# A change to a kernel

A Trainium2 kernel in raw Bass. Each change is traced through the code before it is run; then its result is given, and at the end why.

## The inputs

From the reference program:

~~~python
kernel_name = 'mk_decoder_postln_d1_seqx_r8_2cd312'
~~~

The reference program's inputs, by name, type and shape:

~~~text
x: float32 [16, 256, 128]
ctx_768: float32 [16, 64, 96]
mask_BxS_bk0: bool [16, 256]
L0_attn_Wq: float32 [128, 128]
L0_attn_bq: float32 [128]
L0_attn_Wk: float32 [128, 128]
L0_attn_bk: float32 [128]
L0_attn_Wv: float32 [128, 128]
L0_attn_bv: float32 [128]
L0_attn_gamma: float32 [128]
L0_attn_beta: float32 [128]
L0_xattn_Wq: float32 [128, 128]
L0_xattn_Wkv: float32 [256, 96]
L0_ffn_ln1_w: float32 [2, 128]
L0_ffn_ln1_b: float32 [2, 128]
L0_ffn_ln2_w: float32 [2, 128]
L0_ffn_ln2_b: float32 [2, 128]
L0_ffn_wq: float32 [2, 128, 128]
L0_ffn_wk: float32 [2, 128, 128]
L0_ffn_wv: float32 [2, 128, 128]
L0_ffn_wo: float32 [2, 128, 128]
L0_ffn_bq: float32 [2, 128]
L0_ffn_bk: float32 [2, 128]
L0_ffn_bv: float32 [2, 128]
L0_ffn_bo: float32 [2, 128]
L0_ffn_gate_w: float32 [2, 128, 8]
L0_ffn_gate_b: float32 [2, 8]
L0_ffn_e_w1: float32 [2, 8, 128, 512]
L0_ffn_e_b1: float32 [2, 8, 512]
L0_ffn_e_w2: float32 [2, 8, 512, 128]
L0_ffn_e_b2: float32 [2, 8, 128]
~~~

## The kernel

This version passes the check below. Parts that the changes do not touch are left out, as marked.

~~~python
from contextlib import ExitStack
import numpy as np
import concourse.bass as bass
from concourse import mybir
ALU = mybir.AluOpType
ACT = mybir.ActivationFunctionType
AX = mybir.AxisListType
F32 = mybir.dt.float32
F32R = mybir.dt.float32r
U8 = mybir.dt.uint8
U32 = mybir.dt.uint32
P = 128
B = 16
T = 256
NT = T // P
C = 128
H = 16
DH = C // H
S4 = 4
TC = 64
CC = 96
E = 8
FF = 512
FC = FF // P
K2 = 2
TILES = (K2 * B * T + E * (T - 1)) // T
BIAS_ROWS = (("a_bk", C), ("a_bv", C), ("l0_bv", C), ("l0_bo", C), ("l1_bv", C), ("l1_bo", C), ("m0_b2", E * C))
M0_B2 = sum(width for _, width in BIAS_ROWS[:-1])
WIN = 3
HROWS = WIN * DH
MROW = S4 * HROWS
MREND = MROW + 8
PASSES = B // 2
SCALE = float(DH) ** -0.5
BIG = float(2 ** 32)
HIDE = -1.0e30
LANES = 3
RING = 12
class AT:
    fetch = -29
    prepare = -23
    normalise = -21
    transpose = -19
    project = -16
    split = -15
    spread = -14
    stack = -8
    values_in = {"self": 2, "ffn": 2, "ctx": 0}
ROUNDS = {"self": 12, "ffn": 12, "ctx": 4}
SLOTS = {"self": 12, "ffn": 12, "ctx": 7}
ATTEND = {"self": 17, "ffn": 17, "ctx": 10}
PV_LAG = 2
OUTPUT_SLOTS = {"self": 11, "ffn": 5, "ctx": 7}
PV_GROUPS = {"self": (1, 1, 1, 1, 2, 2, 3, 3, 3, 3, 4, 4), "ctx": (1, 1, 2, 2)}
PV_GROUPS["ffn"] = PV_GROUPS["self"]
SCORE_ROUNDS = [(s, t, u) for s in range(S4) for t, u in ((0, None), (1, 0), (1, 1))]
class Unit:
    def __init__(self, kind, wq, wk, wv, wo=None, bq=None, bk=None, bk2=None, bv2=None, bo2=None, ln_w=None, ln_b=None):
        self.kind, self.n, self.attend, self.groups = kind, ROUNDS[kind], ATTEND[kind], PV_GROUPS[kind]
        self.outputs = self.attend + self.n + PV_LAG
        self.wq, self.wk, self.wv, self.wo = wq, wk, wv, wo
        self.bq, self.bk, self.bk2, self.bv2, self.bo2 = bq, bk, bk2, bv2, bo2
        self.ln_w, self.ln_b = ln_w, ln_b
class Signal:
    def __init__(self, sem, units, per=1):
        self.sem, self.before, total = sem, [], 0
        for unit in units:
            self.before.append(total)
            total += per if isinstance(per, int) else per.get(unit.kind, 0)
    def at(self, g, n=1):
        return self.before[g] + n
class LaneSignal:
    def __init__(self, sems, units, per):
        self.sems, self.value, totals = sems, [], [0] * len(sems)
        for g, unit in enumerate(units):
            totals[g % len(sems)] += 16 * (per if isinstance(per, int) else per.get(unit.kind, 0))
            self.value.append(totals[g % len(sems)])
    def sem(self, g):
        return self.sems[g % len(self.sems)]
    def at(self, g):
        return self.value[g]
class Bank:
    def __init__(self, tensor):
        self.tensor, self.sem, self.value = tensor, None, 0
    def take(self, pe):
        if self.sem is not None:
            pe.wait_ge(self.sem, self.value)
    def until(self, sem, value):
        self.sem, self.value = sem, value
# ... lines 90 to 102 left out
def rest(slots):
    for _ in range(slots):
        yield
def decoder(nc, ins, out):
    top = ExitStack()
    with top:
        def semaphore(name):
            return top.enter_context(nc.semaphore(name))
        def const(name, shape, dtype=F32):
            return top.enter_context(nc.sbuf_tensor(name, shape, dtype))
        sem_setup_dma, sem_late_dma = semaphore("setup_loaded"), semaphore("late_weights_loaded")
        sem_setup, sem_setup_pool, sem_rows_cleared = (semaphore(n) for n in ("setup_step", "setup_pool_step", "rows_cleared"))
        banks = [top.enter_context(nc.psum_tensor(n, [P, 512], F32))
                 for n in ("scores0", "scores1", "scores2", "weights0", "weights1", "values", "tokens", "mixed")]
        score_banks, weight_banks, OB, tokens, mixed = banks[0:3], banks[3:5], banks[5], banks[6], banks[7]
        scratch_x2 = [nc.dram_tensor(f"scratch_x2_{n}", [PASSES, P, NT, C], F32).ap() for n in range(2)]
        scratch_a = [nc.dram_tensor(f"scratch_a_{n}", [PASSES, P, NT, C], F32).ap() for n in range(2)]
        scratch_b = [nc.dram_tensor(f"scratch_b_{n}", [PASSES, P, NT, C], F32).ap() for n in range(2)]
        scratch_x1 = nc.dram_tensor("scratch_x1", [B, P, NT, C], F32).ap()
        windows = [nc.dram_tensor(f"windows{n}", [S4, WIN, DH * S4, 2 * T], F32).ap() for n in range(2)]
        routed_rows = nc.dram_tensor("routed_rows", [E * B * T + T, C], F32).ap()
        expert_rows = nc.dram_tensor("expert_rows", [TILES * T, C], F32).ap()
# ... lines 125 to 131 left out
        pads = const("pads", [P, B, NT])
        keeps = const("keeps", [P, B, NT])
        keybias = const("keybias", [P, B, NT])
        ctxT = const("ctxT", [CC, B, 2, TC])
        K = [const(f"keys{n}", [P, H, T], F32R) for n in range(LANES)]
        Q = [const(f"queries{n}", [P, S4, T], F32R) for n in range(LANES)]
        V = [const(f"v{n}", [P, NT, H, 32]) for n in range(LANES)]
        VX = [const(f"ctx_v{n}", [P, H // 2, 32]) for n in range(LANES)]
        probs = const("probs", [P, RING, 512])
        W = const("parts", [P, 4, 2 * T], F32R)
        QK = const("queries_keys_taken", [P, 2 * T])
        srcT = [const(f"srcT{n}", [P, T]) for n in range(LANES)]
        keeprows = [const(f"keeprows{n}", [P, T], F32R) for n in range(2)]
        xin = [const(f"xin{n}", [P, NT, C]) for n in range(LANES)]
        resid = [const(f"resid{n}", [P, NT, C]) for n in range(LANES)]
        tok = [const(f"tok{n}", [P, NT, C]) for n in range(2)]
# ... lines 148 to 150 left out
        O = [const(f"o{n}", [P, 512]) for n in range(2)]
        AO = [const(f"ao{n}", [P, NT, C]) for n in range(2)]
# ... lines 153 to 227 left out
        pool_step = semaphore("pool_step")
        ones_row = const("ones_row", [1, P])
        def ones_against_maxima(dve, n, heads=S4):
            for a in range(heads):
                i = dve.tensor_scalar(K[n][MROW:MREND, 4 * a:4 * a + 4, :],
                                      max_rows[MROW:MREND, 0:1, None].to_broadcast([MREND - MROW, S4, T]),
                                      max_rows[MROW:MREND, 1 + a:2 + a], None, ALU.mult)
            return i
        setup_ctx = ExitStack()
        with setup_ctx, nc.Block() as block:
            hide_image = setup_ctx.enter_context(nc.sbuf_tensor("hide_image", [P, P], F32))
            max_row_part = setup_ctx.enter_context(nc.sbuf_tensor("max_row_part", [P, S4, 2], F32))
            @block.sync
            def _(sp):
                for dst, src in early:
                    sp.dma_start(dst, src).then_inc(sem_setup_dma, 16)
# ... lines 244 to 286 left out
            def _(dve):
                for n in range(LANES):
                    dve.memset(K[n][:].bitcast(F32), 0.0)
                dve.memset(ones2[:].bitcast(F32), 1.0)
                dve.memset(max_rows[:, 0:1], 1.0)
                dve.wait_ge(sem_setup_pool, 4)
                dve.tensor_copy(hide[:], hide_image[:])
                dve.tensor_copy(ident_r[:], ident[:])
                dve.tensor_reduce(max_rows[:, 1:1 + S4], max_row_part[:], AX.X, ALU.add).then_inc(sem_setup, 1)
                dve.wait_ge(sem_setup, 1)
        with nc.Block() as block:
            @block.sync
            def _(sp):
                sp.wait_ge(sem_setup, 3)
                sp.dma_start(row_parts[1:2, :].bitcast(F32), low_rows.bitcast(F32)).then_inc(sem_setup_dma, 16)
                sp.wait_ge(sem_setup_dma, 16 * (len(early) + 1))
# ... lines 303 to 316 left out
        units = [Unit("self", w["a_wq"], w["a_wk"], w["a_wv"], bq=w["a_bq"], bk2=w["a_bk_parts"], bv2=w["a_bv_parts"])] * B
# ... lines 318 to 323 left out
        for g, U in enumerate(units):
            at = first_slot[g - 1] + units[g - 1].n + (3 if units[g - 1].kind == "ctx" else 0) if g % (3 * B) else 0
            if g % (3 * B):
                last = units[g - 1]
                at = max(at, first_slot[g - 1] + last.attend + last.n - U.attend,
                         first_slot[g - 1] + last.outputs + OUTPUT_SLOTS[last.kind] - U.outputs - 2)
            if g % (3 * B) >= LANES:
                before = units[g - LANES]
                at = max(at, first_slot[g - LANES] + before.attend + before.n - 1 - AT.stack)
            first_slot.append(at)
        def signal(name, per=1):
            return Signal(semaphore(name), units, per)
        def transfers(name, lanes_of, per):
            return LaneSignal([semaphore(f"{name}{n}") for n in range(lanes_of)], units, per)
        fetched, resid_loaded, stored = transfers("fetched", LANES, 1), transfers("resid_loaded", LANES, 1), transfers("stored", 2, 1)
        windows_stored, stacked = transfers("windows_stored", 2, S4), transfers("stacked", LANES, S4 + 1)
        maxrows_placed = transfers("maxrows_placed", LANES, S4)
        tok_ready, transposed, src_ready = signal("tok_ready"), signal("transposed"), signal("src_ready")
        projected, qk_taken = signal("projected"), signal("qk_taken")
        high_ready, split_ready, high_copied = signal("high_ready"), signal("split_ready"), signal("high_copied")
        values_projected, values_taken = signal("values_projected"), signal("values_taken")
        scores_ready, max_taken = signal("scores_ready", ROUNDS), signal("max_taken", ROUNDS)
        maxparts_ready, maxT_ready, maxrows_taken = signal("maxparts_ready"), signal("maxT_ready"), signal("maxrows_taken")
        st_ready, exp_done = signal("st_ready", ROUNDS), signal("exp_done", ROUNDS)
        masked = signal("masked", {"self": 12, "ffn": 12})
        pv_done = signal("pv_done", {kind: groups[-1] for kind, groups in PV_GROUPS.items()})
        o_taken, oT_ready, ao_ready = signal("o_taken"), signal("oT_ready"), signal("ao_ready")
        aoT_ready, aoT_taken, y_ready = (signal(n, {"ffn": 1}) for n in ("aoT_ready", "aoT_taken", "y_ready"))
        res_ready = signal("res_ready")
        norm_var = {"pre": signal("pre_var", {"ffn": 1}), "post": signal("post_var", {"self": 1}),
                    "last": signal("last_var", {"self": 1, "ctx": 1})}
        norm_rstd = {"pre": signal("pre_rstd", {"ffn": 1}), "post": signal("post_rstd", {"self": 1}),
                     "last": signal("last_rstd", {"self": 1, "ctx": 1})}
        norm_var["route"], norm_rstd["route"] = signal("route_var", {"ffn": 1}), signal("route_rstd", {"ffn": 1})
        def by_sequence(name, lanes_of=0, per=1):
            if lanes_of:
                return LaneSignal([semaphore(f"{name}{n}") for n in range(lanes_of)], [None] * B, per)
            return Signal(semaphore(name), [None] * B, per)
        routed_ready, route_transposed, route_src = (by_sequence(n) for n in ("routed_ready", "route_transposed", "route_src"))
        logits_ready, gap_ready, gate_ready = (by_sequence(n) for n in ("route_logits_ready", "route_gap_ready", "route_gate_ready"))
        mask_ready, ranks_ready, ranks_taken = (by_sequence(n) for n in ("route_mask_ready", "route_ranks_ready", "route_ranks_taken"))
        slots_ready, scattered = by_sequence("slots_ready"), by_sequence("scattered", 2, NT * K2)
        gathered_ready, combined = by_sequence("gathered_ready", LANES, NT * K2), by_sequence("combined")
        combined_stored = by_sequence("combined_stored", 2)
        dve_step = semaphore("dve_step")
        dve_steps = [0]
        round_read = [pv_done.at(g, n) for g, U in enumerate(units) for n in U.groups]
        relaid = [stage * B + n for stage in (1, 2) for n in range(LANES)]
        keys_relaid = semaphore("keys_relaid")
        def ctx_keys(g):
            flat = K[g % LANES][:, 0:S4, :].rearrange("p h t -> p (h t)")
            return flat.rearrange("p (s a k) -> p s a k", s=S4, a=S4)
        def routes(g):
            return 2 * B <= g < 3 * B
        def step(instruction):
            dve_steps[0] += 1
            instruction.then_inc(dve_step, 1)
        def settle(dve):
            dve.wait_ge(dve_step, dve_steps[0])
        def source(g):
            seq, stage = g % B, g // B
            pair = (seq % 2, seq // 2)
            if stage == 0:
                return ins["x"][seq].rearrange("(n t) c -> t n c", t=P), None
            if stage == 1:
                return scratch_x1[seq], g - B
            if stage == 2:
                return scratch_x2[pair[0]][pair[1]], g - B
            return scratch_a[pair[0]][pair[1]], g - B
        def target(g):
            seq, stage = g % B, g // B
            if stage == 0:
                return scratch_x1[seq]
            return (scratch_x2 if stage == 1 else scratch_a)[seq % 2][seq // 2]
        def sp_fetch(sp, g):
            src, by = source(g)
            if g >= LANES:
                sp.wait_ge(tok_ready.sem, tok_ready.at(g - LANES))
            if g - LANES >= 3 * B:
                sp.wait_ge(combined_stored.sem(g % B - LANES), combined_stored.at(g % B - LANES))
            if by is not None:
                sp.wait_ge(stored.sem(by), stored.at(by))
            sp.dma_start(xin[g % LANES][:], src).then_inc(fetched.sem(g), 16)
            yield
        def sp_spread(sp, g):
            n = T + TC if units[g].kind == "ctx" else 2 * T
            sp.wait_ge(split_ready.sem, split_ready.at(g))
            sp.wait_ge(high_copied.sem, high_copied.at(g))
            if g >= 2:
                sp.wait_ge(stacked.sem(g - 2), stacked.at(g - 2))
            for a in range(S4):
                sp.dma_start(windows[g % 2][a].rearrange("w r t -> r w t")[:, :, 0:n],
                             W[32 * a:32 * a + 32, 0:WIN, 0:n].bitcast(F32)).then_inc(windows_stored.sem(g), 16)
            yield
        def sp_stack(sp, g):
            n = TC if units[g].kind == "ctx" else T
            sp.wait_ge(windows_stored.sem(g), windows_stored.at(g))
            if g >= LANES:
                sp.wait_ge(st_ready.sem, st_ready.at(g - LANES, units[g - LANES].n))
            if g in relaid:
                sp.wait_ge(keys_relaid, relaid.index(g) + 1)
            src = windows[g % 2].rearrange("a w (d s) t -> (a w d) s t", s=S4)
            sp.dma_start(Q[g % LANES][0:MROW].bitcast(F32), src[:, :, 0:T]).then_inc(stacked.sem(g), 16)
            for a in range(S4):
                rows = slice(a * HROWS, (a + 1) * HROWS)
                keys = ctx_keys(g)[rows, :, a, :] if units[g].kind == "ctx" else K[g % LANES][rows, S4 * a:S4 * a + S4, :]
                sp.dma_start(keys.bitcast(F32), src[rows, :, T:T + n]).then_inc(stacked.sem(g), 16)
            yield
        def sp_maxrows(sp, g):
            sp.wait_ge(maxrows_taken.sem, maxrows_taken.at(g))
            for s in range(S4):
                sp.dma_start(Q[g % LANES][MROW:MREND, s, :].bitcast(F32),
                             M8[g % 2][8 * s:8 * s + 8, :].bitcast(F32)).then_inc(maxrows_placed.sem(g), 16)
            yield
        def sp_resid(sp, g):
            src, by = source(g)
            if g >= LANES:
                sp.wait_ge(res_ready.sem, res_ready.at(g - LANES))
            if g >= 3 * B:
                src = scratch_b[g % 2][g % B // 2]
                sp.wait_ge(combined_stored.sem(g % B), combined_stored.at(g % B))
            sp.dma_start(resid[g % LANES][:], src).then_inc(resid_loaded.sem(g), 16)
            yield
        def sp_store(sp, g):
            sp.wait_ge(res_ready.sem, res_ready.at(g))
            sp.dma_start(target(g), res[g % 2][:]).then_inc(stored.sem(g), 16)
            yield
        def sp_combined(sp, g):
            q = g % B
            sp.wait_ge(combined.sem, combined.at(q))
            sp.dma_start(scratch_b[q % 2][q // 2], xin[g % LANES][:]).then_inc(combined_stored.sem(q), 16)
            yield
        def sp_clear(sp):
            rows = routed_rows[0:E * B * T].rearrange("(i p n) c -> i p (n c)", p=P, n=4)
            for n in range(E * B * T // 512):
                sp.dma_start(rows[n], zeros[:]).then_inc(sem_rows_cleared, 16)
                yield from rest(2)
            sp.dma_start(routed_rows[E * B * T:].rearrange("(p n) c -> p (n c)", n=NT), zeros[:, 0:T]).then_inc(sem_rows_cleared, 16)
            yield
        def sp_late(sp):
            for n, (dst, src) in enumerate(late):
                sp.dma_start(dst, src).then_inc(sem_late_dma, 16)
                yield
        def sp_stages(g):
            U, at = units[g], first_slot[g]
            combined = ((AT.prepare, 2, sp_combined),) if g >= 3 * B else ()
            return combined + ((AT.fetch, 2, sp_fetch), (AT.spread, 1, sp_spread), (AT.stack, 1, sp_stack),
                    (U.n + 2, 0, sp_maxrows), (U.attend + 2, 2, sp_resid), (U.outputs + OUTPUT_SLOTS[U.kind] + 1, 2, sp_store))
        def pe_transpose(pe, g):
            X, U = tokens, units[g]
            pe.wait_ge(tok_ready.sem, tok_ready.at(g))
            tokens_bank.take(pe)
            for t in range(NT):
                i = pe.transpose(X[:, t * P:(t + 1) * P], tok[g % 2][:, t, :], ident[:])
            if U.kind == "self":
                for t in range(NT):
                    i = pe.transpose(X[0:2, T + t * P:T + (t + 1) * P], keep2[g % 2][:, t, :], ident[:])
            i.then_inc(transposed.sem, 1)
            tokens_bank.until(src_ready.sem, src_ready.at(g))
            yield
        def pe_project(pe, g):
            X, U, src = tokens, units[g], srcT[g % LANES]
            pe.wait_ge(src_ready.sem, src_ready.at(g))
            tokens_bank.take(pe)
            pe.matmul(X[:, 0:T], U.wq[:], src[:], start=True, stop=True)
# ... lines 489 to 510 left out
        def pe_scores(pe, g):
            U, keys, queries = units[g], K[g % LANES], Q[g % LANES]
            pe.wait_ge(stacked.sem(g), stacked.at(g))
            for r in range(U.n):
                bank = score_banks[scores_ready.at(g, r) % 3]
# ... lines 516 to 536 left out
        def pe_maxima(pe, g):
            X = mixed
            pe.wait_ge(maxparts_ready.sem, maxparts_ready.at(g))
            mixed_bank.take(pe)
            for t in range(NT):
                i = pe.matmul(X[:, t * P:(t + 1) * P], maxparts[g % 2][:, t, :], ident_r[:], start=True, stop=True)
            i.then_inc(maxT_ready.sem, 1)
            mixed_bank.until(maxrows_taken.sem, maxrows_taken.at(g))
            yield
# ... lines 546 to 607 left out
        def pe_outputs(pe, g):
            X, U = mixed, units[g]
# ... lines 610 to 658 left out
        def pe_stages(g):
            U = units[g]
            route = ((U.outputs + 11, 3, pe_route),) if routes(g) else ()
            return route + ((AT.transpose, 3, pe_transpose), (AT.project, 3, pe_project), (AT.values_in[U.kind], 3, pe_values_in),
                    (0, 0, pe_scores), (U.n + 1, 2, pe_maxima), (U.attend, 1, pe_attend),
                    (U.attend + PV_LAG, 2, pe_values), (U.outputs + 1, 3, pe_outputs))
        def act_source(act, g):
            X, U = tokens, units[g]
            act.wait_ge(transposed.sem, transposed.at(g))
            if g >= LANES and U.kind != "ctx":
                act.wait_ge(values_projected.sem, values_projected.at(g - LANES))
            if U.kind == "self":
                act.copy(keeprows[g % 2][0:2, :], X[0:2, T:2 * T])
            if U.kind == "ffn":
                i = act.activation(srcT[g % LANES][:], X[:, 0:T], ACT.Identity, bias=U.ln_b[:], scale=U.ln_w[:])
            else:
                i = act.copy(srcT[g % LANES][:], X[:, 0:T])
            i.then_inc(src_ready.sem, 1)
            yield
        def act_project(act, g):
            X, U = tokens, units[g]
            act.wait_ge(projected.sem, projected.at(g))
            if g:
                act.wait_ge(split_ready.sem, split_ready.at(g - 1))
            func = ACT.Relu if U.kind == "self" else ACT.Identity
            if U.kind == "ctx":
                i = act.copy(QK[:, 0:T + TC], X[:, 0:T + TC])
            else:
                act.activation(QK[:, 0:T], X[:, 0:T], func, bias=U.bq[:])
                if U.kind == "self":
                    i = act.activation(QK[:, T:2 * T], X[:, T:2 * T], func)
                else:
                    i = act.activation(QK[:, T:2 * T], X[:, T:2 * T], func, bias=U.bk[:])
            i.then_inc(qk_taken.sem, 1)
            yield
        def act_values_in(act, g):
            X, U, lane = tokens, units[g], g % LANES
            act.wait_ge(values_projected.sem, values_projected.at(g))
# ... lines 697 to 710 left out
        def act_maxima(act, g):
            act.wait_ge(maxT_ready.sem, maxT_ready.at(g))
            if g >= 2:
                act.wait_ge(maxrows_placed.sem(g - 2), maxrows_placed.at(g - 2))
            act.copy(M8[g % 2][:], mixed[0:S4 * 8, 0:T]).then_inc(maxrows_taken.sem, 1)
            yield
# ... lines 717 to 729 left out
        def act_outputs(act, g):
            U = units[g]
# ... lines 732 to 742 left out
        def act_route(act, g):
            q = g % B
            act.wait_ge(route_transposed.sem, route_transposed.at(q))
            if q:
                act.wait_ge(logits_ready.sem, logits_ready.at(q - 1))
            act.activation(routedT[:], tokens[:, 0:T], ACT.Identity, bias=w["m0_lnb"][:], scale=w["m0_lnw"][:]).then_inc(route_src.sem, 1)
            yield from rest(5)
            act.wait_ge(gap_ready.sem, gap_ready.at(q))
            act.activation(route_tanh[:, q], route_diff[:], ACT.Tanh, scale=0.5).then_inc(gate_ready.sem, 1)
            yield
        def act_stages(g):
            U = units[g]
            route = ((U.outputs + 12, 1, act_route),) if routes(g) else ()
            return route + ((AT.transpose, 1, act_source), (AT.project, 1, act_project), (AT.values_in[U.kind], 1, act_values_in),
                    (U.n + 1, 1, act_maxima), (U.attend, 0, act_attend), (U.outputs - 1, 1, act_outputs))
        def norm_begin(dve, which, g, z, eps, weight=None):
            stats, meanvar, vareps, rstd = norms[which]
            for t in range(NT):
                i = dve.bn_stats(stats[:, t, :], z[:, t, :])
            step(i)
            stats_done = dve_steps[0]
            yield
            dve.wait_ge(dve_step, stats_done)
            for t in range(NT):
                i = dve.bn_aggr(meanvar[:, t, :], stats[:, t, :])
            step(i)
            settle(dve)
            dve.tensor_scalar(vareps[:], meanvar[:, :, 1], eps, None, ALU.add).then_inc(norm_var[which].sem, 1)
            yield
            if weight is not None:
                for t in range(NT):
                    i = dve.scalar_tensor_tensor(normed[:, t, :], z[:, t, :], meanvar[:, t, 0:1], weight[:],
                                                 ALU.subtract, ALU.mult)
                step(i)
        def norm_end(dve, which, g, z, to):
            stats, meanvar, vareps, rstd = norms[which]
            dve.wait_ge(norm_rstd[which].sem, norm_rstd[which].at(g))
            for t in range(NT):
                i = dve.tensor_scalar(to[:, t, :], z[:, t, :], meanvar[:, t, 0:1], rstd[:, t:t + 1],
                                      ALU.subtract, ALU.mult)
            return i
        def dve_relay(dve, g):
# ... lines 785 to 788 left out
            settle(dve)
            if units[g].kind == "ctx":
                for a in range(S4):
                    i = dve.tensor_scalar(ctx_keys(g)[MROW:MREND, :, a, :],
                                          max_rows[MROW:MREND, 0:1, None].to_broadcast([MREND - MROW, S4, TC]),
                                          max_rows[MROW:MREND, 1 + a:2 + a], None, ALU.mult)
            else:
                i = ones_against_maxima(dve, n, 1)
            i.then_inc(keys_relaid, 1)
            yield
        def dve_prepare(dve, g):
            U, x, seq = units[g], xin[g % LANES], g % B
            dve.wait_ge(fetched.sem(g), fetched.at(g))
            if g >= 3 * B:
                dve.wait_ge(gathered_ready.sem(seq), gathered_ready.at(seq))
                for k in range(K2):
                    for t in range(NT):
                        i = dve.scalar_tensor_tensor(x[:, t, :], gathered[g % LANES][:, t, k, :], gates[:, seq, t, k:k + 1],
                                                     x[:, t, :], ALU.mult, ALU.add)
                    if k == 0:
                        step(i)
                        settle(dve)
                i.then_inc(combined.sem, 1)
                yield
                dve.wait_ge(combined.sem, combined.at(seq))
            if U.kind == "ffn":
                yield from norm_begin(dve, "pre", g, x, 1e-5)
            if U.kind == "self":
                step(dve.tensor_reduce(sums[:], x[:], AX.X, ALU.add))
                settle(dve)
                step(dve.tensor_scalar(gone[:], sums[:], 0.0, None, ALU.is_equal))
                settle(dve)
                if g >= 2:
                    dve.wait_ge(transposed.sem, transposed.at(g - 2))
                dve.tensor_scalar(keybias[:, seq], gone[:], -BIG, None, ALU.mult)
                dve.tensor_scalar(keep2[g % 2][:], gone[:, :, None].to_broadcast([P, NT, 2]), -1.0, 1.0, ALU.mult, ALU.add)
                step(dve.tensor_scalar(keeps[:, seq], gone[:], -1.0, 1.0, ALU.mult, ALU.add))
            yield from rest(1 if U.kind == "ffn" else 2)
            if g >= 2:
                dve.wait_ge(transposed.sem, transposed.at(g - 2))
            if U.kind == "ffn":
                i = norm_end(dve, "pre", g, x, tok[g % 2])
            else:
                settle(dve)
                keep = keeps if U.kind == "self" else pads
                for t in range(NT):
                    i = dve.tensor_scalar(tok[g % 2][:, t, :], x[:, t, :], keep[:, seq, t:t + 1], None, ALU.mult)
            i.then_inc(tok_ready.sem, 1)
            yield
        def dve_split(dve, g):
            U = units[g]
            dve.wait_ge(qk_taken.sem, qk_taken.at(g))
            if g:
                dve.wait_ge(windows_stored.sem(g - 1), windows_stored.at(g - 1))
            flat = W[:].rearrange("p w t -> p (w t)")
            n = T + TC if U.kind == "ctx" else 2 * T
            dve.tensor_copy(W[:, 0, 0:n], QK[:, 0:n]).then_inc(high_ready.sem, 1)
            yield
            dve.wait_ge(high_ready.sem, high_ready.at(g))
            if U.kind == "ctx":
                dve.tensor_tensor(W[:, 1, 0:T], QK[:, 0:T], W[:, 0, 0:T].bitcast(F32), ALU.subtract)
                i = dve.tensor_tensor(W[:, 2, T:n], QK[:, T:n], W[:, 0, T:n].bitcast(F32), ALU.subtract)
            else:
                low = flat[:, 2 * T:].rearrange("p (x y) -> p x y", x=2)[:, :, 0:T]
                i = dve.tensor_tensor(low, QK[:].rearrange("p (x t) -> p x t", x=2),
                                      W[:, 0].bitcast(F32).rearrange("p (x t) -> p x t", x=2), ALU.subtract)
            i.then_inc(split_ready.sem, 1)
            yield
        def dve_scores(dve, g):
# ... lines 858 to 995 left out
        def dve_stages(g):
            U = units[g]
            relay = ((AT.stack, 0, dve_relay),) if g in relaid else ()
            if routes(g):
                relay += ((U.outputs + 6, 2, dve_route),)
            return relay + ((AT.prepare - (1 if g >= 3 * B else 0), 2, dve_prepare), (AT.split, 1, dve_split), (0, 0, dve_scores),
                    (U.outputs + 1, 2, dve_outputs))
        def pool_attend(pool, g):
            U = units[g]
            for r in range(U.n):
                n = st_ready.at(g, r)
                pool.wait_ge(exp_done.sem, n + 1)
                heads, width = (2, T) if r % 6 < 4 else (4, P)
                block = probs[:, n % RING].rearrange("p (h q) -> p h q", h=heads)[:, :, 0:P]
                pool.affine_select(out=block, in_=block, compare_op=ALU.is_ge, fill=0.0, base=0,
                                   pattern=[[0, heads], [1, P]], channel_multiplier=-1).then_inc(masked.sem, 1)
                yield
        def pool_copy_high(pool, g):
            n = T + TC if units[g].kind == "ctx" else 2 * T
            pool.wait_ge(high_ready.sem, high_ready.at(g))
            pool.tensor_copy(W[:, 1, T:n], W[:, 0, T:n].bitcast(F32))
            pool.tensor_copy(W[:, 2, 0:T], W[:, 0, 0:T].bitcast(F32)).then_inc(high_copied.sem, 1)
            yield
        def pool_norm(pool, which, g):
            stats, meanvar, vareps, rstd = norms[which]
            pool.wait_ge(norm_var[which].sem, norm_var[which].at(g))
            pool.tensor_tensor(rstd[:], vareps[:], minus_half[:], ALU.pow).then_inc(norm_rstd[which].sem, 1)
            yield
        def pool_pre(pool, g):
            yield from pool_norm(pool, "pre", g)
        def pool_post(pool, g):
            yield from pool_norm(pool, "post", g)
        def pool_last(pool, g):
            yield from pool_norm(pool, "last", g)
        def pool_route(pool, g):
            q, (stats, meanvar, vareps, rstd) = g % B, norms["route"]
            yield from pool_norm(pool, "route", g)
            pool.wait_ge(norm_rstd["route"].sem, norm_rstd["route"].at(g))
            if q >= 2:
                pool.wait_ge(scattered.sem(q - 2), scattered.at(q - 2))
# ... lines 1036 to 1049 left out
        def pool_gather(pool, g):
            q = g % B
            if q >= LANES:
                pool.wait_ge(combined.sem, combined.at(q - LANES))
            for t in range(NT):
                for k in range(K2):
                    pool.indirect_dma_start(gathered[g % LANES][:, t, k, :], None, expert_rows[:, :],
                                            bass.IndirectOffsetOnAxis(ap=y_index[:, q, t, k:k + 1], axis=0)).then_inc(gathered_ready.sem(q), 16)
                    yield
        def pool_stages(g):
            U = units[g]
            side = ()
            if routes(g):
                side = ((U.outputs + 7, 1, pool_route),)
            if g >= 3 * B:
                side = ((AT.fetch, 1, pool_gather),)
            if U.kind == "ctx":
                return ((AT.split, 1, pool_copy_high), (U.outputs + 5, 1, pool_last))
            if U.kind == "ffn":
                return side + ((AT.prepare + 1, 1, pool_pre), (AT.split, 1, pool_copy_high), (U.attend, 0, pool_attend))
            return ((AT.split, 1, pool_copy_high), (U.attend, 0, pool_attend), (U.outputs + 5, 1, pool_post),
                    (U.outputs + 9, 1, pool_last))
        def attention(items, extra=()):
            def emit(eng, stages, more=()):
                interleave([(first_slot[g] + at, rank, stage(eng, g)) for g in items for at, rank, stage in stages(g)] + list(more))
            with nc.Block() as block:
                @block.sync
                def _(sp):
                    emit(sp, sp_stages, [(0, 3, stage(sp)) for stage in extra])
                    for g in items[-2:]:
                        sp.wait_ge(stored.sem(g), stored.at(g))
                    sp.wait_ge(sem_late_dma, 16 * len(late))
                @block.tensor
                def _(pe):
                    emit(pe, pe_stages)
                @block.scalar
                def _(act):
                    emit(act, act_stages)
                @block.vector
                def _(dve):
                    emit(dve, dve_stages)
                @block.gpsimd
                def _(pool):
                    emit(pool, pool_stages)
        tokens_bank, mixed_bank = Bank(tokens), Bank(mixed)
        attention(range(3 * B), extra=[sp_late, sp_clear])
        def token_experts():
            WEIGHTS = 6
# ... lines 1098 to 1100 left out
            def signal(name, per=1):
                return Signal(semaphore("tile_" + name), one, per)
            def transfers(name, lanes_of, per=1):
                return LaneSignal([semaphore(f"tile_{name}{n}") for n in range(lanes_of)], one, per)
# ... lines 1105 to 1107 left out
            table_step, table_ready = semaphore("table_step"), semaphore("table_ready")
# ... lines 1109 to 1130 left out
            def sp_rows(sp, j):
                b = sp.value_load(tile_place[0:1, j:j + 1], min_val=0, max_val=E * B)
                if j >= LANES:
                    sp.wait_ge(transposed.sem, transposed.at(j - LANES))
                sp.dma_start(xin[j % LANES][:].rearrange("p n c -> p (n c)"),
                             blocks[bass.ds(b, 1)].rearrange("o p f -> p (o f)")).then_inc(rows_loaded.sem(j), 16)
                yield
            def sp_weights(sp, j):
                lane = j % WEIGHTS
                e = sp.value_load(tile_expert[0:1, j:j + 1], min_val=0, max_val=E - 1)
                if j >= WEIGHTS:
                    sp.wait_ge(y_taken.sem, y_taken.at(j - WEIGHTS))
                sp.dma_start(hidden_w[lane], ins["m0_w1"][bass.ds(e, 1)].rearrange("o p f -> p (o f)")).then_inc(weights_loaded.sem(j), 16)
                sp.dma_start(hidden_b[lane], ins["m0_b1"][:, bass.ds(e, 1), :].rearrange("p o c -> p (o c)")).then_inc(weights_loaded.sem(j), 16)
                sp.dma_start(out_w[lane], ins["m0_w2"][bass.ds(e, 1)].rearrange("o p c n -> p (o c) n")).then_inc(weights_loaded.sem(j), 16)
                sp.dma_start(out_b[lane], biases_out[bass.ds(e, 1)].to_broadcast([P, C])).then_inc(weights_loaded.sem(j), 16)
                yield
            def sp_store(sp, j):
                sp.wait_ge(y_taken.sem, y_taken.at(j))
                sp.dma_start(results[j], y_of[j % LANES]).then_inc(stored.sem(j), 16)
                yield
            def pe_rows(pe, j):
                bank = token_banks[j % 2]
                pe.wait_ge(rows_loaded.sem(j), rows_loaded.at(j))
                if j >= 2:
                    pe.wait_ge(src_ready.sem, src_ready.at(j - 2))
                for t in range(NT):
                    i = pe.transpose(bank[:, t * P:(t + 1) * P], xin[j % LANES][:, t, :], ident[:])
                i.then_inc(transposed.sem, 1)
                yield
            def pe_hidden(pe, j):
                pe.wait_ge(src_ready.sem, src_ready.at(j))
                pe.wait_ge(weights_loaded.sem(j), weights_loaded.at(j))
                for half in range(2):
# ... lines 1165 to 1186 left out
            def act_rows(act, j):
                act.wait_ge(transposed.sem, transposed.at(j))
                if j >= LANES:
                    act.wait_ge(hidden_ready.sem, hidden_ready.at(j - LANES, 2))
                act.activation(srcT[j % LANES][:], token_banks[j % 2][:, 0:T], ACT.Identity, bias=lnb[:], scale=lnw[:]).then_inc(src_ready.sem, 1)
                yield
            def act_hidden(act, j):
                if j >= LANES:
                    act.wait_ge(y_ready.sem, y_ready.at(j - LANES))
                for half in range(2):
                    n = hidden_ready.at(j, half)
                    act.wait_ge(hidden_ready.sem, n + 1)
                    for k in range(2):
                        c = 2 * half + k
                        i = act.activation(hidden_of[j % LANES][:, c, :], hidden_banks[n % 3][:, k * T:(k + 1) * T], ACT.Gelu,
                                           bias=hidden_b[j % WEIGHTS][:, c:c + 1])
                    i.then_inc(gelu_done.sem, 1)
                    yield
            def dve_out(dve, j):
                dve.wait_ge(y_ready.sem, y_ready.at(j))
                if j >= LANES:
                    dve.wait_ge(stored.sem(j - LANES), stored.at(j - LANES))
                dve.tensor_tensor(y_of[j % LANES].rearrange("p (t c) -> p t c", t=NT),
                                  y_banks[j % 2][:, 0:NT * C].rearrange("p (t c) -> p t c", t=NT),
                                  out_b[j % WEIGHTS][:, None, :].to_broadcast([P, NT, C]), ALU.add).then_inc(y_taken.sem, 1)
                yield
            def dve_table(dve):
                n = 0
                def done(instruction):
                    nonlocal n
                    n += 1
                    instruction.then_inc(table_step, 1)
                    dve.wait_ge(table_step, n)
# ... lines 1220 to 1246 left out
            def emit(eng, *stages):
                interleave([(2 * j + at, rank, stage(eng, j)) for j in range(TILES) for at, rank, stage in stages])
            with nc.Block() as block:
                @block.sync
                def _(sp):
                    for q in range(B - 2, B):
                        sp.wait_ge(scattered.sem(q), scattered.at(q))
                    sp.wait_ge(table_ready, 1)
                    emit(sp, (-9, 0, sp_rows), (-8, 1, sp_weights), (7, 2, sp_store))
                    for j in range(TILES - LANES, TILES):
                        sp.wait_ge(stored.sem(j), stored.at(j))
                @block.tensor
                def _(pe):
                    emit(pe, (-4, 2, pe_rows), (0, 0, pe_hidden), (3, 1, pe_out))
                @block.scalar
                def _(act):
                    emit(act, (-3, 1, act_rows), (0, 0, act_hidden))
                @block.vector
                def _(dve):
                    dve_table(dve)
                    emit(dve, (5, 0, dve_out))
        token_experts()
        attention(range(3 * B, 4 * B))
        def sequence_experts():
# ... lines 1271 to 1273 left out
            def signal(name, per=1):
                return Signal(semaphore("expert_" + name), one, per)
            def transfers(name, lanes_of, per):
                return LaneSignal([semaphore(f"expert_{name}{n}") for n in range(lanes_of)], one, per)
# ... lines 1278 to 1294 left out
            logits, top, index = logits_rows, top_rows, index_rows
            def sp_fetch(sp, q):
                if q >= LANES:
                    sp.wait_ge(tok_ready.sem, tok_ready.at(q - LANES))
                sp.dma_start(xin[q % LANES][:], scratch_a[q % 2][q // 2]).then_inc(fetched.sem(q), 16)
                yield
            def sp_base(sp, q):
                if q >= LANES:
                    sp.wait_ge(base_ready.sem, base_ready.at(q - LANES))
                sp.dma_start(x_kept[q % LANES][:], scratch_a[q % 2][q // 2]).then_inc(base_loaded.sem(q), 16)
                sp.dma_start(x2_kept[q % LANES], scratch_x2[q % 2][q // 2]).then_inc(base_loaded.sem(q), 16)
                yield
# ... lines 1307 to 1320 left out
            def sp_store(sp, q):
                sp.wait_ge(res_ready.sem, res_ready.at(q))
                sp.dma_start(out[q].rearrange("(n t) c -> t n c", t=P), res[q % 2][:]).then_inc(stored.sem(q), 16)
                yield
            def pe_gate(pe, q):
                pe.wait_ge(tok_ready.sem, tok_ready.at(q))
                if q:
                    pe.wait_ge(src_ready.sem, src_ready.at(q - 1))
                for t in range(NT):
                    i = pe.transpose(tokens[:, t * P:(t + 1) * P], tok[q % 2][:, t, :], ident[:])
                i.then_inc(transposed.sem, 1)
                yield
                pe.wait_ge(src_ready.sem, src_ready.at(q))
                if q:
                    pe.wait_ge(cw_ready.sem, cw_ready.at(q - 1))
# ... lines 1336 to 1367 left out
            def act_gate(act, q):
                act.wait_ge(transposed.sem, transposed.at(q))
                if q >= LANES:
                    act.wait_ge(hidden_ready.sem, hidden_ready.at(q - LANES, 2 * K2))
                if q >= 2:
                    act.wait_ge(logits_ready.sem, logits_ready.at(q - 2))
                act.activation(srcT[q % LANES][:], tokens[:, 0:T], ACT.Identity, bias=lnb[:], scale=lnw[:],
                               accum_out=hsum[q % 2][:]).then_inc(src_ready.sem, 1)
                yield from rest(2)
                act.wait_ge(diff_ready.sem, diff_ready.at(q))
                act.activation(tanh[q % 2][:], diff[q % 2][:], ACT.Tanh, scale=0.5).then_inc(weights_ready.sem, 1)
                yield
# ... lines 1380 to 1393 left out
            def norm_stats(dve, which, z):
                stats, meanvar, vareps, rstd = norms[which]
                for t in range(NT):
                    i = dve.bn_stats(stats[:, t, :], z[:, t, :])
                step(i)
            def norm_var_of(dve, which, since, done):
                stats, meanvar, vareps, rstd = norms[which]
                dve.wait_ge(dve_step, since)
                for t in range(NT):
                    i = dve.bn_aggr(meanvar[:, t, :], stats[:, t, :])
                step(i)
                settle(dve)
                dve.tensor_scalar(vareps[:], meanvar[:, :, 1], 1e-5, None, ALU.add).then_inc(done.sem, 1)
            def norm_apply(dve, which, z, to):
                stats, meanvar, vareps, rstd = norms[which]
                for t in range(NT):
                    i = dve.tensor_scalar(to[:, t, :], z[:, t, :], meanvar[:, t, 0:1], rstd[:, t:t + 1],
                                          ALU.subtract, ALU.mult)
                return i
            def dve_gate(dve, q):
                lane, two = q % LANES, q % 2
                dve.wait_ge(fetched.sem(q), fetched.at(q))
                norm_stats(dve, "pre", xin[lane])
                since = dve_steps[0]
# ... lines 1418 to 1421 left out
                if q >= 2:
                    dve.wait_ge(transposed.sem, transposed.at(q - 2))
                norm_apply(dve, "pre", xin[lane], tok[two]).then_inc(tok_ready.sem, 1)
                yield from rest(2)
                dve.wait_ge(logits_ready.sem, logits_ready.at(q))
# ... lines 1427 to 1440 left out
                dve.tensor_scalar(halves[two][:, 0:1], tanh[two][:], 0.5, 0.5, ALU.mult, ALU.add)
                dve.tensor_scalar(halves[two][:, 1:2], tanh[two][:], -0.5, 0.5, ALU.mult, ALU.add).then_inc(halves_ready.sem, 1)
                yield
                dve.wait_ge(spread_ready.sem, spread_ready.at(q))
# ... lines 1445 to 1470 left out
            def pool_rstd(pool, which, var, rstd_of, q):
                stats, meanvar, vareps, rstd = norms[which]
                pool.wait_ge(var.sem, var.at(q))
                pool.tensor_tensor(rstd[:], vareps[:], minus_half[:], ALU.pow).then_inc(rstd_of.sem, 1)
            def pool_first(pool, q):
                pool_rstd(pool, "pre", first_var, first_rstd, q)
                yield
            def pool_last(pool, q):
                pool_rstd(pool, "last", last_var, last_rstd, q)
                yield
            def pool_base(pool, q):
# ... lines 1482 to 1488 left out
                for e in range(K2):
                    pool.tensor_scalar(out_b[lane][:, e], out_b[lane][:, e], cw2[lane][:, e:e + 1], None, ALU.mult).then_inc(pool_step, 1)
                for e in range(K2):
                    pool.wait_ge(pool_step, 4 * q + 3 + e)
# ... lines 1493 to 1495 left out
            def emit(eng, *stages):
                interleave([(4 * q + at, rank, stage(eng, q)) for q in range(B) for at, rank, stage in stages])
            with nc.Block() as block:
                @block.sync
                def _(sp):
                    emit(sp, (-14, 1, sp_fetch), (-5, 0, sp_weights), (-1, 1, sp_base), (12, 2, sp_store))
                    for q in range(B - 2, B):
                        sp.wait_ge(stored.sem(q), stored.at(q))
                @block.tensor
                def _(pe):
                    emit(pe, (0, 0, pe_hidden), (3, 1, pe_out), (-8, 2, pe_gate))
                @block.scalar
                def _(act):
                    emit(act, (0, 0, act_hidden), (-8, 1, act_gate))
                @block.vector
                def _(dve):
                    emit(dve, (4, 0, dve_out), (-12, 1, dve_gate))
                @block.gpsimd
                def _(pool):
                    emit(pool, (-11, 0, pool_first), (8, 0, pool_last), (2, 1, pool_base))
        sequence_experts()
def _by_lane(a):
    return a.reshape(a.shape[:-1] + (S4, S4, DH)).swapaxes(-3, -2).swapaxes(-2, -1).reshape(a.shape)
# ... lines 1519 to 1548 left out
def kernel(**inputs):
    import concourse.bacc as _bacc
    from concourse.bass_utils import run_bass_kernel_spmd as _run
    arrays = _layout({k: np.asarray(v) for k, v in inputs.items()})
    nc = _bacc.Bacc("TRN2", target_bir_lowering=False, num_devices=1)
    ins = {k: nc.dram_tensor(f"in_{k}", a.shape, mybir.dt.from_np(a.dtype), kind="ExternalInput").ap()
           for k, a in arrays.items()}
    out = nc.dram_tensor("out", (B, T, C), F32, kind="ExternalOutput").ap()
    decoder(nc, ins, out)
    r = _run(nc, [{f"in_{k}": a for k, a in arrays.items()}], core_ids=[0])
    return r.results[0]["out"]
~~~

## The check

Each version is built for the chip and then run in the instruction-level simulator with its race detector on. The run must end, and the outputs must be finite and agree with the reference within bounds. A version can fail by a data race, a semaphore race, a deadlock, NaN or inf, wrong values, a read of memory that it has not written, or a refusal by the build. The simulator fills memory that was never written with NaN and refuses most reads of bytes that still belong to an earlier tile.

## Change 1, to the kernel above

~~~diff
--- before.py
+++ after.py
@@ -338,7 +338,8 @@
         fetched, resid_loaded, stored = transfers("fetched", LANES, 1), transfers("resid_loaded", LANES, 1), transfers("stored", 2, 1)
         windows_stored, stacked = transfers("windows_stored", 2, S4), transfers("stacked", LANES, S4 + 1)
         maxrows_placed = transfers("maxrows_placed", LANES, S4)
-        tok_ready, transposed, src_ready = signal("tok_ready"), signal("transposed"), signal("src_ready")
+        tok_by_dve, tok_by_pool = signal("tok_by_dve", {"self": 1, "ffn": 1}), signal("tok_by_pool", {"ctx": 1})
+        transposed, src_ready = signal("transposed"), signal("src_ready")
         projected, qk_taken = signal("projected"), signal("qk_taken")
         high_ready, split_ready, high_copied = signal("high_ready"), signal("split_ready"), signal("high_copied")
         values_projected, values_taken = signal("values_projected"), signal("values_taken")
@@ -364,6 +365,9 @@
         mask_ready, ranks_ready, ranks_taken = (by_sequence(n) for n in ("route_mask_ready", "route_ranks_ready", "route_ranks_taken"))
         slots_ready, scattered = by_sequence("slots_ready"), by_sequence("scattered", 2, NT * K2)
         gathered_ready, combined = by_sequence("gathered_ready", LANES, NT * K2), by_sequence("combined")
+        def tok_ready(g):
+            made = tok_by_pool if units[g].kind == "ctx" else tok_by_dve
+            return made.sem, made.at(g)
         combined_stored = by_sequence("combined_stored", 2)
         dve_step = semaphore("dve_step")
         dve_steps = [0]
@@ -398,7 +402,7 @@
         def sp_fetch(sp, g):
             src, by = source(g)
             if g >= LANES:
-                sp.wait_ge(tok_ready.sem, tok_ready.at(g - LANES))
+                sp.wait_ge(*tok_ready(g - LANES))
             if g - LANES >= 3 * B:
                 sp.wait_ge(combined_stored.sem(g % B - LANES), combined_stored.at(g % B - LANES))
             if by is not None:
@@ -467,11 +471,12 @@
         def sp_stages(g):
             U, at = units[g], first_slot[g]
             combined = ((AT.prepare, 2, sp_combined),) if g >= 3 * B else ()
-            return combined + ((AT.fetch, 2, sp_fetch), (AT.spread, 1, sp_spread), (AT.stack, 1, sp_stack),
+            spread = () if U.kind == "ctx" else ((AT.spread, 1, sp_spread),)
+            return combined + spread + ((AT.fetch - (6 if U.kind == "ctx" else 0), 2, sp_fetch), (AT.stack, 1, sp_stack),
                     (U.n + 2, 0, sp_maxrows), (U.attend + 2, 2, sp_resid), (U.outputs + OUTPUT_SLOTS[U.kind] + 1, 2, sp_store))
         def pe_transpose(pe, g):
             X, U = tokens, units[g]
-            pe.wait_ge(tok_ready.sem, tok_ready.at(g))
+            pe.wait_ge(*tok_ready(g))
             tokens_bank.take(pe)
             for t in range(NT):
                 i = pe.transpose(X[:, t * P:(t + 1) * P], tok[g % 2][:, t, :], ident[:])
@@ -675,6 +680,16 @@
                 i = act.copy(srcT[g % LANES][:], X[:, 0:T])
             i.then_inc(src_ready.sem, 1)
             yield
+        def act_spread(act, g):
+            n = T + TC if units[g].kind == "ctx" else 2 * T
+            act.wait_ge(split_ready.sem, split_ready.at(g))
+            act.wait_ge(high_copied.sem, high_copied.at(g))
+            if g >= 2:
+                act.wait_ge(stacked.sem(g - 2), stacked.at(g - 2))
+            for a in range(S4):
+                act.dma_start(windows[g % 2][a].rearrange("w r t -> r w t")[:, :, 0:n],
+                             W[32 * a:32 * a + 32, 0:WIN, 0:n].bitcast(F32)).then_inc(windows_stored.sem(g), 16)
+            yield
         def act_project(act, g):
             X, U = tokens, units[g]
             act.wait_ge(projected.sem, projected.at(g))
@@ -753,7 +768,8 @@
         def act_stages(g):
             U = units[g]
             route = ((U.outputs + 12, 1, act_route),) if routes(g) else ()
-            return route + ((AT.transpose, 1, act_source), (AT.project, 1, act_project), (AT.values_in[U.kind], 1, act_values_in),
+            spread = ((AT.spread + 1, 2, act_spread),) if U.kind == "ctx" else ()
+            return route + spread + ((AT.transpose, 1, act_source), (AT.project, 1, act_project), (AT.values_in[U.kind], 1, act_values_in),
                     (U.n + 1, 1, act_maxima), (U.attend, 0, act_attend), (U.outputs - 1, 1, act_outputs))
         def norm_begin(dve, which, g, z, eps, weight=None):
             stats, meanvar, vareps, rstd = norms[which]
@@ -762,6 +778,8 @@
             step(i)
             stats_done = dve_steps[0]
             yield
+            if U.kind == "ctx":
+                return
             dve.wait_ge(dve_step, stats_done)
             for t in range(NT):
                 i = dve.bn_aggr(meanvar[:, t, :], stats[:, t, :])
@@ -830,10 +848,9 @@
                 i = norm_end(dve, "pre", g, x, tok[g % 2])
             else:
                 settle(dve)
-                keep = keeps if U.kind == "self" else pads
                 for t in range(NT):
-                    i = dve.tensor_scalar(tok[g % 2][:, t, :], x[:, t, :], keep[:, seq, t:t + 1], None, ALU.mult)
-            i.then_inc(tok_ready.sem, 1)
+                    i = dve.tensor_scalar(tok[g % 2][:, t, :], x[:, t, :], keeps[:, seq, t:t + 1], None, ALU.mult)
+            i.then_inc(tok_by_dve.sem, 1)
             yield
         def dve_split(dve, g):
             U = units[g]
@@ -1010,6 +1027,15 @@
                 pool.affine_select(out=block, in_=block, compare_op=ALU.is_ge, fill=0.0, base=0,
                                    pattern=[[0, heads], [1, P]], channel_multiplier=-1).then_inc(masked.sem, 1)
                 yield
+        def pool_prepare(pool, g):
+            x, seq = xin[g % LANES], g % B
+            pool.wait_ge(fetched.sem(g), fetched.at(g))
+            if g >= 2:
+                pool.wait_ge(transposed.sem, transposed.at(g - 2))
+            for t in range(NT):
+                i = pool.tensor_scalar(tok[g % 2][:, t, :], x[:, t, :], pads[:, seq, t:t + 1], None, ALU.mult)
+            i.then_inc(tok_by_pool.sem, 1)
+            yield
         def pool_copy_high(pool, g):
             n = T + TC if units[g].kind == "ctx" else 2 * T
             pool.wait_ge(high_ready.sem, high_ready.at(g))
@@ -1064,7 +1090,7 @@
             if g >= 3 * B:
                 side = ((AT.fetch, 1, pool_gather),)
             if U.kind == "ctx":
-                return ((AT.split, 1, pool_copy_high), (U.outputs + 5, 1, pool_last))
+                return ((AT.normalise - 6, 1, pool_prepare), (AT.split, 1, pool_copy_high), (U.outputs + 5, 1, pool_last))
             if U.kind == "ffn":
                 return side + ((AT.prepare + 1, 1, pool_pre), (AT.split, 1, pool_copy_high), (U.attend, 0, pool_attend))
             return ((AT.split, 1, pool_copy_high), (U.attend, 0, pool_attend), (U.outputs + 5, 1, pool_post),
~~~

### Trace

1. The diff, hunk by hunk.
- Signals: `tok_ready` is replaced by `tok_by_dve` (1 per self and ffn unit, 0 per ctx) and `tok_by_pool` (1 per ctx).
- A function `tok_ready(g)` returns a semaphore and a value.
- `sp_fetch` waits on `*tok_ready(g - LANES)`, guarding `xin[g % 3]`.
- `sp_stages` drops `sp_spread` for ctx and moves ctx fetches from slot -29 to -35.
- `pe_transpose` waits on `*tok_ready(g)`, guarding reads of `tok[g % 2]`.
- `act_spread` is new: four DMAs from `W` to `windows[g % 2]`, signalling `windows_stored`.
- `act_stages` places it at -13 for ctx.
- `norm_begin` gains `if U.kind == "ctx": return`.
- `dve_prepare` always uses `keeps` and increments `tok_by_dve.sem`.
- `pool_prepare` is new: it writes `tok[g % 2]` from `xin[g % 3]` and `pads`, and increments `tok_by_pool`.
- `pool_stages` places it at -27 for ctx.

2. Unit kinds. `relaid` holds 16, 17, 18 (stage 1) and 32, 33, 34 (stage 2). The ctx branch of `dve_relay` lays the keys out for ctx, and the else branch restores them, which fits ctx as stage 1. `pool_gather` applies to g >= 48 but only the ffn return includes `side`, so stage 3 is ffn. `pool_route` at 32..47 likewise makes stage 2 ffn. The counts are therefore self 0..15, ctx 16..31, ffn 32..63. The list itself is partly left out, but the stage tuples settle this.

3. Is `U` defined inside `norm_begin`? It is neither a parameter nor a local. `decoder` has `for g, U in enumerate(units):` at function level, so `U` is a closure variable. The later `round_read` comprehension has its own scope. When the generators run, `U` is the last unit, 63, an ffn. The test is false on every printed call and the return never fires. No name error follows, and the norms are not cut short.

4. Does anything then keep `dve_prepare` from running for ctx? The `dve_stages` return still contains `(AT.prepare - (1 if g >= 3 * B else 0), 2, dve_prepare)` for every g, and that line is not in the diff. Inside `dve_prepare` at g = 16: it waits for `fetched`, skips the `g >= 3 * B`, ffn and self branches, runs `rest(2)`, waits for `transposed.at(14)`, enters the else branch, calls `settle(dve)`, and writes `tok[0][:, t, :]` from `xin[1]` times `keeps[:, 0, t]`. Nothing closes this suspicion: ctx tokens are still made on the vector engine.

5. The second writer at g = 16. `pool_prepare` waits for `fetched.at(16)` and `transposed.at(14)`, then writes `tok[0][:, t, :]` from `xin[1]` times `pads[:, 0, t]`. Both engines wait on the same two events and neither waits on the other. The Trainium skill's overview says engines run in parallel and synchronise only through semaphores. Both write all 128 partitions and all 256 columns of `tok[0]`: two unordered writes to the same bytes.

6. Could a later wait order them indirectly? The Pool instruction sits at slot -27, and the DVE write two slots after -23, at -21. Slots order only the emission on each engine. The only printed signal from this Pool write is `tok_by_pool`, which SP and PE wait on. DVE needs `transposed.at(14)`, value 15, whereas the PE transpose of 16 gives 17. `settle` waits on DVE's own step count. Lines of `dve_scores` and `dve_outputs` are left out, but those interleaved at this point serve units before 16, whose tokens do not depend on Pool's new write. The printed waits leave the pair unordered.

7. The reader. PE for g = 16 waits for `tok_by_pool >= 1`, then transposes `tok[0]`. DVE's write of the same tile waits only for `transposed >= 15`, so it may fall before, during or after that read. A middle unit, g = 24, has the same shape: `tok_by_pool >= 9` for PE, `transposed.at(22)` = 23 for DVE. The last, g = 31, repeats it on `tok[1]`.

8. `xin` reuse. `sp_fetch` for g = 19 rewrites `xin[1]` after `tok_by_pool >= 1`. That covers Pool's read of unit 16 but not DVE's read in its prepare. By this wait alone, DMA write against DVE read is a second unordered pair.

9. Counts on `tok_by_dve`. Self gives 16. Ctx adds 0 to `before`, so `tok_ready(32)` asks for 17. DVE increments for 16..31 as well, reaching 32 before unit 32. The wait for 17 is met by unit 16's increment, so PE can read `tok[0]` for unit 32 before DVE has written it. Extra increments loosen the waits and cause no hang. All of them come from DVE in its own order.

10. Values. DVE multiplies by `keeps`, Pool by `pads`. Where these differ and DVE lands last before the PE read, ctx tokens are wrong. This depends on the schedule and comes after the race.

11. Does a deadlock come first? The ctx spacing is at least 7 slots. Fetch at -35 for g waits for the tokens of g - 3, at least 21 slots earlier and emitted at -27, so at -48 relative to g: earlier. Pool's wait on `transposed.at(g - 2)` refers to -19 - 14 = -33, before -27. For g = 16 the DRAM source needs `stored.at(0)`, long past. No cycle appears in the printed order.

12. `act_spread` at -13 takes over the waits of `sp_spread`: `split_ready`, `high_copied`, and `stacked(g - 2)` at -8 - 14 = -22. `sp_stack` waits for `windows_stored.at(g)`, still 4 x 16 per unit. `dve_split` of g + 1 also waits for it before rewriting `W`. Two issuing engines share `windows_stored`, yet unit g's DMAs start only after `stacked(g - 2)`, which follows `windows_stored(g - 2)`. DMA from ACT is HWDGE with F32 on both sides, so it is legal.

13. Legality of Pool's `tensor_scalar`: its operands are in SBUF, with a per-partition scalar, as in `pool_base`. The writer of `pads` is in left-out setup lines. `sequence_experts` uses its own `tok_ready`, whose definition is probably in lines left out; this stays open.

14. Weighing. The double write of `tok[0]` at unit 16 by DVE and Pool is unordered on every schedule and is met first. The early-met `tok_by_dve` waits follow, and wrong values are a consequence. The race detector should report a data race on `tok`.

Verdict before the run: it fails with a data race (chance of passing: 2 in 100).

### Result

The version failed with a data race.

~~~text
RaceCondition: Single-core race (core 0)
READ(tok0) without proper synchronization with prior op WRITE(tok0) which is DVE instruction #688, but this READ is only synchronized with DVE instructions through #682.
Prior Instruction I-10893 : DVE TensorScalarPtr wait:S[dve_step]>=179 out=[dt.float32@tok0_set:[[256, 128], [1, 128]]] in=[dt.float32@xin1_set:[[256, 128], [1, 128]], dt.float32@keeps_set:[[32, 128], [1, 1]]] op0=AluOpType.mult reverse0=False op1=AluOpType.bypass reverse1=False apply_transpose=False is_tensor_scalar_addr=False is_scalar_tensor_tensor=False is_tensor_tensor_scan=False negate_second_output=False 
Current Instruction I-3514 :  PE Matmult wait:S[values_taken]>=16 out=[dt.float32@tokens_set:[[512, 128], [1, 128]]] in=[dt.float32@ident_set:[[128, 128], [1, 128]], dt.float32@tok0_set:[[256, 128], [1, 128]]] start_tensor_calc=True stop_tensor_calc=True is_transpose=True tile_size=(128, 128) tile_position=(0, 0) 
~~~

## Trying a fix

Step 4 found the fault: `dve_stages` still lists `dve_prepare` for ctx. The message's DVE instruction #688 is that second write of `tok0`, from `xin1` and `keeps`; the PE transpose is ordered with DVE only through #682, since it waits on `tok_by_pool`. Dropping the ctx stage also cures steps 8 and 9.

~~~diff
--- before.py
+++ after.py
@@ -1016,5 +1016,6 @@
             if routes(g):
                 relay += ((U.outputs + 6, 2, dve_route),)
-            return relay + ((AT.prepare - (1 if g >= 3 * B else 0), 2, dve_prepare), (AT.split, 1, dve_split), (0, 0, dve_scores),
+            prepare = () if U.kind == "ctx" else ((AT.prepare - (1 if g >= 3 * B else 0), 2, dve_prepare),)
+            return relay + prepare + ((AT.split, 1, dve_split), (0, 0, dve_scores),
                     (U.outputs + 1, 2, dve_outputs))
         def pool_attend(pool, g):
~~~

Pool alone then makes ctx tokens, from `pads`. Its waits on `fetched` and `transposed.at(g - 2)` guard both tiles, and `tok_by_dve` reaches 16 before unit 32 asks for 17. The inert test in `norm_begin` stays. The remaining risk is a left-out DVE line that relied on the removed `settle` or waits, or a hidden fault in `act_spread`; the printed waits of the latter are complete. Chance of passing: 85 in 100.

The patched version passed the check.

The run confirms that without the ctx stage of `dve_prepare` the check passes; it was not run on a chip. The patch cures the fault, adds no wait, and gives up no part of the change. No run tested the `xin` reuse and the `tok_by_dve` counts apart. The test in `norm_begin` never fires for the units traced in step 3 and can be deleted, but deleting it alone would not cure the race.

## Why change 1 failed

The rule is in the Trainium skill's overview: the engines run in parallel and synchronise only through semaphores, so a read must be ordered, directly or through other waits, against every engine's write to the same bytes. Before the change DVE alone wrote `tok`, and its `tok_ready` increment followed the write that `pe_transpose` waited for. A chip would be harmed too: PE could read tokens scaled by `keeps`, or a mixture.

The trace in hindsight. The forecast was right. Steps 4 and 7 decided it. Step 14 expected the report at "The double write of `tok[0]`"; the message names the pair of step 7 instead, from the same cause.
Steps 5, 6 and 14 go too far in calling the two writes unordered. Work for earlier units can order them: DVE waits on `norm_rstd`, which Pool raises in its own queue order. With the printed spacing, `pool_post` of unit 12 stands at slot -24 of unit 16, behind `pool_prepare` at -27. The DVE call that would wait for it is left out, so the order is not settled here, and the message reports no race between the two writes. Such an order would not help PE, which still does not wait for the DVE write.
Step 12 holds: with `AT.stack = -8` and a spacing of at least 7, SP's stack of unit g - 2 is issued at slot -22 or earlier, before `act_spread` at -13, and the wait on `stacked` in `act_spread` orders its completion. The patched version keeps `act_spread` as it was and passed.
Steps 2, 6 and 13 leaned partly on left-out lines. Step 3's answer on `norm_begin` is borne out: no name error follows, since the first run reached the race, and the patched version passed with that test still in place.

To carry over. When work moves to another engine for one kind of unit, check that the old engine's stage really stops for that kind, and that the variable a guard tests holds the unit in hand when the guard runs; otherwise the reader waits on the new writer's semaphore while the old one still writes.
